# A change to a kernel

A Trainium2 kernel in raw Bass. Each change is traced through the code before it is run; then its result is given, and at the end why.

## The inputs

The reference program's inputs, by name, type and shape:

~~~text
x: float32 [32, 256, 512]
adj: float32 [256, 256]
L0_gnn_wq: float32 [256]
L0_gnn_wk: float32 [256]
L0_gnn_bm: float32 [256]
L1_gnn_W_lang: float32 [512, 512]
L1_gnn_W_grav: float32 [512, 512]
L1_gnn_W_V: float32 [512, 512]
L1_gnn_W_O: float32 [512, 512]
L1_gnn_gate_logit: float32 []
L1_gnn_log_sigma: float32 []
L2_gnn_bias: float32 [512]
L3_gnn_W_lang: float32 [512, 512]
L3_gnn_W_grav: float32 [512, 512]
L3_gnn_W_V: float32 [512, 512]
L3_gnn_W_O: float32 [512, 512]
L3_gnn_gate_logit: float32 []
L3_gnn_log_sigma: float32 []
~~~

## The kernel

This version passes the check below. Parts that the changes do not touch are left out, as marked.

~~~python
from contextlib import ExitStack
import concourse.bass as bass
from concourse import mybir
from concourse.alu_op_type import AluOpType as ALU
F32 = mybir.dt.float32
F32R = mybir.dt.float32r
ACT = mybir.ActivationFunctionType
AX = mybir.AxisListType
P = 128
TILE_ORDER = (2, 0, 1, 3)
U = 512
EPS_LN = 1e-5
EPS_KERNEL = 1e-8
SLOPE = 0.01
DVE_LINKS = 18
def gnn_stack(nc, x, adj, wq, wk, bm, w1l, w1g, w1v, w1o, gate1, sigma1, bias2,
              w3l, w3g, w3v, w3o, gate3, sigma3, out):
    batches, nodes, feats = x.shape
    NT = nodes // P
    FT = feats // P
    TURNS = batches // 2
    x_tiles = x.rearrange("b (t p) n -> p (b t) n", p=P)
    out_tiles = out.rearrange("b (t p) n -> p (b t) n", p=P)
    ctx = ExitStack()
    with ctx:
        def sbuf(name, shape, dtype=F32):
            return ctx.enter_context(nc.sbuf_tensor(name, shape, dtype))
        def sem(name):
            return ctx.enter_context(nc.semaphore(name))
        def sems(name):
            return [sem(f"{name}{s}") for s in range(2)]
# ... lines 32 to 47 left out
        w_lo = [{k: sbuf(f"w{l}{k}_lo", [P, FT, U], F32R) for k in names} for l in range(2)]
        full = [sbuf(f"full{s}", [P, 8, U]) for s in range(2)]
        X = [f[:, 0:2, :] for f in full]
        CUR = [f[:, 2:4, :] for f in full]
        M = [f[:, 4:8, :] for f in full]
        XS = [sbuf(f"xs{s}", [P, 4, U], F32R) for s in range(2)]
        ZS = [sbuf(f"zs{s}", [P, 8, U], F32R) for s in range(2)]
        VS = [sbuf(f"vs{s}", [P, 4, U], F32R) for s in range(2)]
# ... lines 56 to 72 left out
        degm = [sbuf(f"degm{s}", [P, 2, NT]) for s in range(2)]
        rdeg = [sbuf(f"rdeg{s}", [P, 2, NT]) for s in range(2)]
        coef = [sbuf(f"coef{s}", [P, NT]) for s in range(2)]
        psum = [ctx.enter_context(nc.psum_tensor(f"psum{s}", [P, 4, U], F32)) for s in range(2)]
        XH = [t[:, 0:2, :] for t in XS]
        XL = [t[:, 2:4, :] for t in XS]
        def cut(t, a, b, width):
            return t[:, a:b, :].rearrange("p a (c w) -> p (a c) w", w=width)
        HTH = [cut(t, 0, 2, nodes) for t in XS]
        HTL = [cut(t, 2, 4, nodes) for t in XS]
        YTH = [cut(t, 2, 4, nodes) for t in ZS]
        YTL = [cut(t, 4, 6, nodes) for t in ZS]
        VH = [t[:, 0:2, :] for t in VS]
        VL = [t[:, 2:4, :] for t in VS]
        ATT = [[f[:, u, :] for u in (6, 7, 2, 3)] for f in full]
        ATH = [[t[:, u, :] for u in range(4)] for t in VS]
        ATL = [[t[:, u, :] for u in (0, 1, 6, 7)] for t in ZS]
        ZH = [[cut(t, 4 * k, 4 * k + 2, nodes) for k in range(2)] for t in ZS]
        ZL = [[cut(t, 4 * k + 2, 4 * k + 4, nodes) for k in range(2)] for t in ZS]
        KTH = [cut(t, 0, 1, nodes) for t in ZS]
        KTL = [cut(t, 1, 2, nodes) for t in ZS]
        def plain(ap):
            return ap.bitcast(F32)
        def halves(row):
            return row.rearrange("p (t m) -> p t m", m=nodes)
        def squares(row):
            return row.rearrange("p (t m) -> p t m", m=P)
        x_loaded = sems("x_loaded")
        xh_ready = sems("xh_ready")
        xl_ready = sems("xl_ready")
        yt_done = sems("yt_done")
        yth_ready = sems("yth_ready")
        ytl_ready = sems("ytl_ready")
        kmat_ready = sems("kmat_ready")
        kb_done = sems("kb_done")
        dq_ready = sems("dq_ready")
# ... lines 109 to 114 left out
        atl_ready = sems("atl_ready")
        att_sum = sems("att_sum")
        s_done = sems("s_done")
        agg_done = sems("agg_done")
# ... lines 119 to 154 left out
        l2_done = sems("l2_done")
        stored = sems("stored")
        dve_link = sems("dve_link")
        adj_loaded = sem("adj_loaded")
# ... lines 159 to 168 left out
        adj_prep = sem("adj_prep")
        half = [full[0][:, 0:4, :], full[0][:, 4:8, :], full[1][:, 0:4, :], full[1][:, 4:8, :]]
        jobs = [("l", 0, half[0]), ("g", 0, half[1]), ("o", 0, half[3]), ("vo", 0, half[2]),
                ("l", 1, half[1]), ("g", 1, half[0]), ("o", 1, half[3]), ("vo", 1, half[2])]
# ... lines 173 to 176 left out
        adj_nat = half[3][:, 0, :].rearrange("p (t m) -> p t m", m=nodes)
        adj_rhs = full[1][:, 5:7, 0:nodes + 2]
        w2_full = half[3][:, 3, :].rearrange("p (t m) -> p t m", m=nodes)
        scratch = [half[3][:, 1 + t, U - P:U] for t in range(NT)]
        block = ctx.enter_context(nc.Block())
        @block.sync
        def _(sp):
# ... lines 184 to 193 left out
            sp.dma_start(bias2_row[:], bias2.unsqueeze(0).to_broadcast([P, U])).then_inc(small_loaded, 16)
            for l, (g, sg) in enumerate(((gate1, sigma1), (gate3, sigma3))):
                sp.dma_start(gate_in[:, l, 0:1], g.unsqueeze(0).to_broadcast([P, 1])).then_inc(small_loaded, 16)
                sp.dma_start(gate_in[:, l, 1:2], sg.unsqueeze(0).to_broadcast([P, 1])).then_inc(small_loaded, 16)
# ... lines 198 to 204 left out
            def load(s, j):
                sp.dma_start(X[s], x_tiles[:, bass.ds((j * 2 + s) * NT, NT), :]).then_inc(x_loaded[s], 16)
            def store(s, j):
                sp.wait_ge(cur_ready[s], j * 8 + 8)
                sp.dma_start(out_tiles[:, bass.ds((j * 2 + s) * NT, NT), :], CUR[s]).then_inc(stored[s], 16)
            sp.wait_ge(prep_pe, 32)
            load(0, 0)
# ... lines 212 to 220 left out
            for s in range(2):
                sp.wait_ge(stored[s], 16 * TURNS)
        @block.tensor
        def _(pe):
            mm = nc.tensor.matmul
            def product(dst, terms, late=1, wait=None):
                early = [(a[0], a[2]) for a in terms] + [(a[1], a[2]) if late else (a[0], a[3]) for a in terms]
                last = [(a[0], a[3]) if late else (a[1], a[2]) for a in terms]
                for n, (a, b) in enumerate(early):
                    mm(dst, a, b, start=(n == 0), stop=False)
                if wait:
                    pe.wait_ge(*wait)
                for n, (a, b) in enumerate(last):
                    ins = mm(dst, a, b, start=False, stop=(n == len(last) - 1))
                return ins
            def flip(dst, src):
                return mm(dst, src, ident[:], is_transpose=True, start=True, stop=True)
            pe.wait_ge(ident_ready, 1)
            pe.wait_ge(adj_loaded, 16 * 5)
            for c in range(NT):
                for o in range(NT):
                    last = flip(psum[1][:, 3, c * nodes + o * P:c * nodes + (o + 1) * P],
                                adj_nat[:, o, c * P:(c + 1) * P])
            last.then_inc(adj_t_done, 1)
            for q, (kind, l, src) in enumerate(jobs):
                if q == 1:
                    pe.wait_ge(adj_prep, 1)
                for n in needs[q]:
                    pe.wait_ge(w_loaded[n], 16)
                if q >= 2:
                    pe.wait_ge(prep_out, 4 * (q - 1))
                if kind == "vo":
                    pe.wait_ge(prep_out, 4 * q)
                for t in range(FT):
                    dst = psum[q % 2][:, t, :]
# ... lines 256 to 262 left out
            def adj_x(s, j):
                pe.wait_ge(xh_ready[s], j + 1)
                pe.wait_ge(cos_ready[s], j * 2)
                for t in TILE_ORDER:
                    cols = slice(t * P, (t + 1) * P)
                    product(psum[s][:, t, 0:nodes + 2],
                            [(XH[s][:, c, cols], XL[s][:, c, cols], adj_rhs_hi[:, c, :], adj_rhs_lo[:, c, :])
                             for c in range(NT)],
                            late=0, wait=(xl_ready[s], j + 1) if t == TILE_ORDER[0] else None).then_inc(yt_done[s], 1)
            def k_rows(s, j):
                pe.wait_ge(kmat_ready[s], j + 1)
                for t in range(FT):
                    flip(psum[s][:, 2, t * P:(t + 1) * P], squares(M[s][:, 2, :])[:, t, :])
                flip(psum[s][:, 1, 0:P], M[s][:, 3, 0:P]).then_inc(kb_done[s], 1)
            def aggregate(s, j, tiles):
                if 0 in tiles:
                    pe.wait_ge(res_ready[s], j * 8)
                for t in tiles:
                    pe.wait_ge(ath_ready[s], j * 4 + (t + 1))
                    for o, bank in enumerate((3, 0)):
                        for y in (YTH, YTL):
                            mm(psum[s][:, bank, :], y[s][:, t, o * P:(o + 1) * P], ATH[s][t],
                               start=(t == 0 and y is YTH), stop=False)
                    pe.wait_ge(atl_ready[s], j * 4 + (t + 1))
                    for o, bank in enumerate((3, 0)):
                        last = mm(psum[s][:, bank, :], YTH[s][:, t, o * P:(o + 1) * P], ATL[s][t],
                                  start=False, stop=(t == FT - 1))
                        if t == FT - 1:
                            last.then_inc(agg_done[s], 1)
            def softmax_sums(s, j):
                pe.wait_ge(att_sum[s], j * 3 + 3)
                for t in range(FT):
                    last = mm(psum[s][:, 2, t:t + 1], ATT[s][3][:, t * P:(t + 1) * P], ones[:],
                              start=True, stop=True)
                last.then_inc(s_done[s], 1)
            def sum_rows(s, j):
                pe.wait_ge(smat_ready[s], j + 1)
                for t in range(FT):
                    last = flip(psum[s][:, 1, t * P:(t + 1) * P], squares(M[s][:, 3, :])[:, t, :])
                last.then_inc(rb_done[s], 1)
            def transpose_x(s, j, l):
                for n in range(NT):
                    pe.wait_ge(cur_ready[s], j * 8 + (4 * l + n + 1))
                    for d in range(FT):
                        c = (d % 2) * nodes + n * P
                        last = flip(psum[s][:, 1 + d // 2, c:c + P], CUR[s][:, n, d * P:(d + 1) * P])
                        if n == NT - 1 and d % 2:
                            last.then_inc(ht_done[s], 1)
            def project(s, j, l, kind, e):
                if kind == 0 and e == 0:
                    pe.wait_ge(hth_ready[s], j * 4 + (2 * l + 2))
                bank = (3, 0, 1, 2)[2 * kind + e // 2]
                wh, wl = w_hi[l]["lg"[kind]], w_lo[l]["lg"[kind]]
                cols = slice(e * P, (e + 1) * P)
                last = product(psum[s][:, bank, (e % 2) * nodes:(e % 2 + 1) * nodes],
                               [(wh[:, d, cols], wl[:, d, cols], HTH[s][:, d, :], HTL[s][:, d, :])
                                for d in range(FT)],
                               wait=(htl_ready[s], j * 4 + (2 * l + 2)) if kind == 0 and e == 0 else None)
                if e % 2:
                    last.then_inc(z_done[s], 1)
            def gram(s, j, l, kind, n):
                if n == 0:
                    pe.wait_ge(zl_ready[s], j * 8 + (4 * l + 2 * kind + 1))
                    pe.wait_ge(zh_ready[s], j * 8 + (4 * l + 2 * kind + 2))
                zh, zl = ZH[s][kind], ZL[s][kind]
                cols = slice(n * P, (n + 1) * P)
                hi = [(zh[:, e, cols], zh[:, e, :]) for e in range(FT)]
                lo = [p for e in range(FT) for p in ((zh[:, e, cols], zl[:, e, :]), (zl[:, e, cols], zh[:, e, :]))]
                for i, (a, b) in enumerate(hi + lo):
                    if n == 0 and i == len(hi):
                        pe.wait_ge(zl_ready[s], j * 8 + (4 * l + 2 * kind + 2))
                    last = mm(psum[s][:, (3, 1)[kind], n * nodes:(n + 1) * nodes], a, b,
                              start=(i == 0), stop=(i == 3 * FT - 1))
                if n == NT - 1:
                    last.then_inc(gram_done[s], 1)
            def values(s, j, l, n):
                cols = slice(n * P, (n + 1) * P)
                wh, wl = w_hi[l]["vo"], w_lo[l]["vo"]
                product(psum[s][:, 2 * n, :],
                        [(HTH[s][:, d, cols], HTL[s][:, d, cols], wh[:, d, :], wl[:, d, :])
                         for d in range(FT)]).then_inc(v_done[s], 1)
            def norm_rows(s, j, l):
                pe.wait_ge(mat_ready[s], j * 2 + (l + 1))
                pe.wait_ge(vl_ready[s], j * 4 + (2 * l + 1))
                for t in range(4):
                    last = flip(psum[s][:, 0, t * P:(t + 1) * P], squares(M[s][:, 2, :])[:, t, :])
                last.then_inc(bc_done[s], 1)
            def transpose_k(s, j, l, lo_next=None):
                pe.wait_ge(k_ready[s], j * 2 + (l + 1))
                if l == 1 and lo_next is not None:
                    pe.wait_ge(kmat_ready[s], lo_next + 1)
                for m in range(NT):
                    for n in range(NT):
                        last = flip(psum[s][:, 3, m * nodes + n * P:m * nodes + (n + 1) * P],
                                    halves(M[s][:, 0, :])[:, n, m * P:(m + 1) * P])
                last.then_inc(kt_done[s], 1)
            def mix_values(s, j, l, lo_next=None):
                pe.wait_ge(kth_ready[s], j * 2 + (l + 1))
                pe.wait_ge(vl_ready[s], j * 4 + (2 * l + 2))
                for n in range(NT):
                    if n == 1 and lo_next is not None:
                        pe.wait_ge(dq_ready[s], lo_next + 1)
                    cols = slice(n * P, (n + 1) * P)
                    product(psum[s][:, n, :],
                            [(KTH[s][:, m, cols], KTL[s][:, m, cols], VH[s][:, m, :], VL[s][:, m, :])
                             for m in range(NT)],
                            late=0, wait=(ktl_ready[s], j * 2 + (l + 1)) if n == 0 else None).then_inc(kv_done[s], 1)
            def layer2(s, j):
                pe.wait_ge(x2h_ready[s], j * 2 + 2)
                for m in range(NT):
                    cols = slice(m * P, (m + 1) * P)
                    product(psum[s][:, 2 + m, :],
                            [(w2_hi[:, n, cols], w2_lo[:, n, cols], XH[s][:, n, :], XL[s][:, n, :])
                             for n in range(NT)],
                            wait=(x2l_ready[s], j * 2 + 2) if m == 0 else None).then_inc(l2_done[s], 1)
            def first_layer(s, j):
                adj_x(s, j)
                k_rows(s, j)
                aggregate(s, j, (0, 1, 2, 3))
                softmax_sums(s, j)
                sum_rows(s, j)
                transpose_x(s, j, 0)
            def middle_slot(s, js, l, r, jr):
                norm_rows(r, jr, 0)
                for e in range(FT):
                    project(s, js, l, 0, e)
                transpose_k(r, jr, 0)
                project(s, js, l, 1, 0)
                mix_values(r, jr, 0)
                for e in range(1, FT):
                    project(s, js, l, 1, e)
                gram(s, js, l, 0, 0)
                gram(s, js, l, 0, 1)
                layer2(r, jr)
                gram(s, js, l, 1, 0)
                gram(s, js, l, 1, 1)
                values(s, js, l, 0)
                transpose_x(r, jr, 1)
                values(s, js, l, 1)
            def seam_slot(s, js, l, r, jr, jn):
                if jr is not None:
                    norm_rows(r, jr, 1)
                for e in range(3):
                    project(s, js, l, 0, e)
                if jn is not None:
                    adj_x(r, jn)
                project(s, js, l, 0, 3)
                if jr is not None:
                    transpose_k(r, jr, 1, jn)
                if jn is not None:
                    k_rows(r, jn)
                project(s, js, l, 1, 0)
                if jr is not None:
                    mix_values(r, jr, 1, jn)
                project(s, js, l, 1, 1)
                if jn is not None:
                    aggregate(r, jn, (0, 1))
                project(s, js, l, 1, 2)
                project(s, js, l, 1, 3)
                gram(s, js, l, 0, 0)
                gram(s, js, l, 0, 1)
                if jn is not None:
                    aggregate(r, jn, (2, 3))
                gram(s, js, l, 1, 0)
                if jn is not None:
                    softmax_sums(r, jn)
                gram(s, js, l, 1, 1)
                if jn is not None:
                    sum_rows(r, jn)
                values(s, js, l, 0)
                values(s, js, l, 1)
                if jn is not None:
                    transpose_x(r, jn, 0)
            def tail(r, j):
                norm_rows(r, j, 1)
                transpose_k(r, j, 1)
                mix_values(r, j, 1)
            first_layer(0, 0)
            seam_slot(0, 0, 0, 1, None, 0)
            with pe.Fori(0, TURNS - 1) as i:
                middle_slot(1, i, 0, 0, i)
                middle_slot(0, i, 1, 1, i)
                seam_slot(1, i, 1, 0, i, i + 1)
# ... lines 446 to 452 left out
        def _(act):
            def run(dst, src, func=ACT.Copy, **kw):
                return nc.scalar.activation(dst, src, func, **kw)
            act.wait_ge(small_loaded, 16 * 7)
            for l in range(2):
                run(gate_tmp[:, l, 0:1], gate_in[:, l, 0:1], ACT.Exp, scale=-1.0).then_inc(gate_exp, 1)
                run(inv_s2[l][:], gate_in[:, l, 1:2], ACT.Exp, scale=-2.0).then_inc(gate_exp, 1)
            for q, (kind, l, _) in enumerate(jobs):
                if kind == "o":
                    continue
                for t in range(FT):
                    act.wait_ge(prep_pe, 4 * q + t + 1)
                    run(w_hi[l][kind][:, t, :], psum[q % 2][:, t, :]).then_inc(prep_hi, 1)
            def split_x(s, j):
                act.wait_ge(x_loaded[s], j * 16 + 16)
                act.wait_ge(v_done[s], j * 4)
                run(XH[s], X[s]).then_inc(xh_ready[s], 1)
            def split_adj_x(s, j):
                for n, t in enumerate(TILE_ORDER):
                    act.wait_ge(yt_done[s], j * 4 + (n + 1))
                    run(YTH[s][:, t, :], psum[s][:, t, 0:nodes]).then_inc(yth_ready[s], 1)
            def softmax_factors(s, j):
                act.wait_ge(dq_ready[s], j + 1)
                run(a_col[s][:], dq[s][:], ACT.Exp)
                run(b_col[s][:], dq[s][:], ACT.Exp, scale=SLOPE).then_inc(cols_exp[s], 1)
                act.wait_ge(rows_ready[s], j * 2 + 1)
                run(M[s][:, 1, :], M[s][:, 1, :], ACT.Exp, scale=SLOPE - 1.0).then_inc(rows_exp[s], 1)
                act.wait_ge(rows_ready[s], j * 2 + 2)
                run(M[s][:, 0, :], M[s][:, 0, :], ACT.Exp, scale=1.0 - SLOPE).then_inc(rows_exp[s], 1)
            def low_slope(s, j, t):
                if t == 0:
                    act.wait_ge(cols_exp[s], j + 1)
                    act.wait_ge(rows_exp[s], j * 2 + 1)
                if t == 2:
                    act.wait_ge(stored[s], j * 16)
                run(ATT[s][t], M[s][:, 1, :], scale=b_col[s][:, t:t + 1]).then_inc(btmp_ready[s], 1)
            def split_att(s, j, t):
                if t == 0:
                    act.wait_ge(kv_done[s], j * 4)
                act.wait_ge(att_ready[s], j * 4 + (t + 1))
                run(ATH[s][t], ATT[s][t]).then_inc(ath_ready[s], 1)
            def sum_row(s, j):
                act.wait_ge(rb_done[s], j + 1)
                run(M[s][:, 0, :], psum[s][:, 1, :]).then_inc(rrow_ready[s], 1)
            def relu_rows(s, j):
                for o in range(NT):
                    act.wait_ge(scaled_ready[s], j * 2 + (o + 1))
                    run(M[s][:, 1 + o, :], M[s][:, 1 + o, :], ACT.Relu,
                        bias=bm_col[:, o:o + 1]).then_inc(relu_ready[s], 1)
            def split_xt(s, j, l):
                for h in range(2):
                    act.wait_ge(ht_done[s], j * 4 + (2 * l + h + 1))
                    run(XH[s][:, h, :], psum[s][:, 1 + h, :]).then_inc(hth_ready[s], 1)
            def split_z(s, j, l, kind, part):
                act.wait_ge(z_done[s], j * 8 + (4 * l + 2 * kind + part + 1))
                run(ZS[s][:, 4 * kind + part, :],
                    psum[s][:, (3, 0, 1, 2)[2 * kind + part], :]).then_inc(zh_ready[s], 1)
            def split_v(s, j, l, n):
                act.wait_ge(v_done[s], j * 4 + (2 * l + n + 1))
                run(VH[s][:, n, :], psum[s][:, 2 * n, :]).then_inc(vh_ready[s], 1)
            def sq_row(s, j, l):
                act.wait_ge(bc_done[s], j * 2 + (l + 1))
                run(M[s][:, 3, 0:nodes], psum[s][:, 0, nodes:2 * nodes]).then_inc(sqrow_ready[s], 1)
            def gauss(s, j, l):
                act.wait_ge(dist_ready[s], j * 2 + (l + 1))
                m = halves(M[s][:, 1, :])
                for n in range(NT):
                    last = run(m[:, n, :], m[:, n, :], ACT.Exp, scale=inv_s2[l][:], bias=gbias[s][:, n:n + 1])
                last.then_inc(gauss_ready[s], 1)
            def split_kt(s, j, l):
                act.wait_ge(kt_done[s], j * 2 + (l + 1))
                run(ZS[s][:, 0, :], psum[s][:, 3, :]).then_inc(kth_ready[s], 1)
            def split_x2(s, j):
                for n in range(NT):
                    act.wait_ge(cur_ready[s], j * 8 + (2 + n + 1))
                    run(XH[s][:, n, :], CUR[s][:, n, :]).then_inc(x2h_ready[s], 1)
            def attention(s, j, t):
                low_slope(s, j, t)
                low_slope(s, j, t + 1)
                split_att(s, j, t)
                split_att(s, j, t + 1)
            def first_layer(s, j):
                split_x(s, j)
                split_adj_x(s, j)
                softmax_factors(s, j)
                attention(s, j, 0)
                attention(s, j, 2)
                sum_row(s, j)
                relu_rows(s, j)
                split_xt(s, j, 0)
            def middle_slot(s, js, l, r, jr):
                sq_row(r, jr, 0)
                gauss(r, jr, 0)
                split_z(s, js, l, 0, 0)
                split_z(s, js, l, 0, 1)
                split_kt(r, jr, 0)
                split_z(s, js, l, 1, 0)
                split_x2(r, jr)
                split_z(s, js, l, 1, 1)
                split_v(s, js, l, 0)
                split_xt(r, jr, 1)
                split_v(s, js, l, 1)
            def seam_slot(s, js, l, r, jr, jn):
                if jn is not None:
                    split_x(r, jn)
                if jr is not None:
                    sq_row(r, jr, 1)
                    gauss(r, jr, 1)
                split_z(s, js, l, 0, 0)
                if jn is not None:
                    split_adj_x(r, jn)
                split_z(s, js, l, 0, 1)
                if jr is not None:
                    split_kt(r, jr, 1)
                if jn is not None:
                    softmax_factors(r, jn)
                    attention(r, jn, 0)
                split_z(s, js, l, 1, 0)
                split_z(s, js, l, 1, 1)
                if jn is not None:
                    attention(r, jn, 2)
                    sum_row(r, jn)
                    relu_rows(r, jn)
                split_v(s, js, l, 0)
                split_v(s, js, l, 1)
                if jn is not None:
                    split_xt(r, jn, 0)
            def tail(r, j):
                sq_row(r, j, 1)
                gauss(r, j, 1)
                split_kt(r, j, 1)
            first_layer(0, 0)
            seam_slot(0, 0, 0, 1, None, 0)
            with act.Fori(0, TURNS - 1) as i:
                middle_slot(1, i, 0, 0, i)
                middle_slot(0, i, 1, 1, i)
# ... lines 589 to 596 left out
        def _(dve):
# ... lines 598 to 601 left out
            def own(s, j, ins):
                links[s] += 1
                ins.then_inc(dve_link[s], 1)
                dve.wait_ge(dve_link[s], j * DVE_LINKS + links[s])
            def low(dst, src, hi):
                return tt(dst, src, plain(hi), ALU.subtract)
            prep = [0]
            def link(ins):
                prep[0] += 1
                ins.then_inc(prep_link, 1)
                dve.wait_ge(prep_link, prep[0])
# ... lines 613 to 635 left out
            hi = 0
            for q, (kind, l, _) in enumerate(jobs):
                for t in range(FT):
                    src = psum[q % 2][:, t, :]
# ... lines 640 to 646 left out
            def norm_stats(s, j, layer):
                for n in range(NT):
                    dve.wait_ge(res_ready[s], j * 8 + (2 * layer + n + 1))
                    ins = nc.vector.bn_stats(stats[s][:, n, :], CUR[s][:, n, :])
                ins.then_inc(stats_ready[s], 1)
                dve.wait_ge(stats_ready[s], j * 4 + (layer + 1))
                nc.vector.tensor_copy(count[s][:], stats[s][:, 0, 0:1])
                for n in range(NT):
                    ins = nc.vector.bn_aggr(mv[s][:, n, :], stats[s][:, n, :])
                ins.then_inc(mean_ready[s], 1)
                dve.wait_ge(mean_ready[s], j * 4 + (layer + 1))
                ts(veps[s][:], mv[s][:, :, 1], EPS_LN, None, ALU.add).then_inc(var_ready[s], 1)
            def normalise(s, j, layer):
                dve.wait_ge(rstd_ready[s], j * 4 + (layer + 1))
                for n in range(NT):
                    ins = ts(CUR[s][:, n, :], CUR[s][:, n, :], mv[s][:, n, 0:1], rstd[s][:, n:n + 1],
                             ALU.subtract, ALU.mult)
                    ins.then_inc(cur_ready[s], 1)
            def split_adj_x(s, j):
                for n, t in enumerate(TILE_ORDER):
                    dve.wait_ge(yth_ready[s], j * 4 + (n + 1))
                    low(YTL[s][:, t, :], psum[s][:, t, 0:nodes], YTH[s][:, t, :]).then_inc(ytl_ready[s], 1)
                own(s, j, nc.vector.tensor_copy(qk[s][:], psum[s][:, :, nodes:nodes + 2]))
                own(s, j, nc.vector.reduce_max(qmax_col[s][:], qk[s][:, :, 0], AX.X))
                nc.vector.tensor_copy(squares(M[s][:, 2, :]), qk[s][:, :, 1:2].to_broadcast([P, FT, P]))
                nc.vector.tensor_copy(M[s][:, 3, 0:P],
                                      qmax_col[s][:].to_broadcast([P, P])).then_inc(kmat_ready[s], 1)
            def softmax_args(s, j):
                dve.wait_ge(kb_done[s], j + 1)
                own(s, j, nc.vector.reduce_max(qmax[s][:], psum[s][:, 1, 0:P], AX.X))
                ts(dq[s][:], qk[s][:, :, 0], qmax[s][:], None, ALU.subtract).then_inc(dq_ready[s], 1)
                ts(M[s][:, 1, :], psum[s][:, 2, :], qmax[s][:], 0.0, ALU.add,
                   ALU.max).then_inc(rows_ready[s], 1)
                ts(M[s][:, 0, :], psum[s][:, 2, :], qmax[s][:], 0.0, ALU.add,
                   ALU.min).then_inc(rows_ready[s], 1)
            def attention(s, j, t):
                dve.wait_ge(rows_exp[s], j * 2 + 2)
                dve.wait_ge(btmp_ready[s], j * 4 + (t + 1))
                stt(ATT[s][t], M[s][:, 0, :], a_col[s][:, t:t + 1], ATT[s][t],
                    ALU.mult, ALU.max).then_inc(att_ready[s], 1)
            def split_att(s, j, t):
                dve.wait_ge(ath_ready[s], j * 4 + (t + 1))
                low(ATL[s][t], ATT[s][t], ATH[s][t]).then_inc(atl_ready[s], 1)
            def sum_squares(s, j):
                dve.wait_ge(s_done[s], j + 1)
                own(s, j, nc.vector.reciprocal(rsum[s][:], psum[s][:, 2, 0:FT]))
                nc.vector.tensor_copy(squares(M[s][:, 3, :]),
                                      rsum[s][:].unsqueeze(2).to_broadcast([P, FT, P])).then_inc(smat_ready[s], 1)
            def scale_agg(s, j):
                dve.wait_ge(rrow_ready[s], j + 1)
                for o, bank in enumerate((3, 0)):
                    dve.wait_ge(agg_done[s], j * 2 + (o + 1))
                    tt(M[s][:, 1 + o, :], psum[s][:, bank, :], M[s][:, 0, :],
                       ALU.mult).then_inc(scaled_ready[s], 1)
            def add_x(s, j):
                for o in range(NT):
                    dve.wait_ge(relu_ready[s], j * 2 + (o + 1))
                    ins = tt(CUR[s][:, o, :], M[s][:, 1 + o, :], X[s][:, o, :], ALU.add)
                    ins.then_inc(res_ready[s], 1)
            def split_xt(s, j, l):
                for h in range(2):
                    dve.wait_ge(hth_ready[s], j * 4 + (2 * l + h + 1))
                    low(XL[s][:, h, :], psum[s][:, 1 + h, :], XH[s][:, h, :]).then_inc(htl_ready[s], 1)
            def split_z(s, j, l, kind, part):
                dve.wait_ge(zh_ready[s], j * 8 + (4 * l + 2 * kind + part + 1))
                low(ZS[s][:, 4 * kind + 2 + part, :], psum[s][:, (3, 0, 1, 2)[2 * kind + part], :],
                    ZS[s][:, 4 * kind + part, :]).then_inc(zl_ready[s], 1)
            def split_v(s, j, l, n):
                dve.wait_ge(vh_ready[s], j * 4 + (2 * l + n + 1))
                low(VL[s][:, n, :], psum[s][:, 2 * n, :], VH[s][:, n, :]).then_inc(vl_ready[s], 1)
            def cosine_start(s, j, l):
                dve.wait_ge(gram_done[s], j * 4 + (2 * l + 1))
                for n in range(NT):
                    nc.vector.tensor_tensor_reduce(
                        squares(M[s][:, 2, :])[:, n, :], psum[s][:, 3, n * (nodes + P):n * (nodes + P) + P], ident[:],
                        1.0, 0.0, ALU.mult, ALU.add, diag[s][:, 0, n:n + 1])
                own(s, j, stt(halves(M[s][:, 0, :]), halves(psum[s][:, 3, :]), 0.0, adj_off[:],
                              ALU.max, ALU.mult))
                ts(sq_l[s][:], diag[s][:, 0, :], EPS_KERNEL ** 2, None, ALU.max)
            def gauss_start(s, j, l):
                dve.wait_ge(gram_done[s], j * 4 + (2 * l + 2))
                for n in range(NT):
                    ins = nc.vector.tensor_tensor_reduce(
                        squares(M[s][:, 2, :])[:, 2 + n, :], psum[s][:, 1, n * (nodes + P):n * (nodes + P) + P], ident[:],
                        1.0, 0.0, ALU.mult, ALU.add, diag[s][:, 1, n:n + 1])
                own(s, j, ins)
                own(s, j, ts(rnq[s][:, 1, :], diag[s][:, 1, :], -0.5, None, ALU.mult))
                ts(gbias[s][:], rnq[s][:, 1, :], inv_s2[l][:], None, ALU.mult).then_inc(sq_ready[s], 1)
            def norm_squares(s, j, l):
                dve.wait_ge(rn_ready[s], j * 2 + (l + 1))
                nc.vector.tensor_copy(
                    squares(M[s][:, 2, :]),
                    rnq[s][:].rearrange("p a b -> p (a b)").unsqueeze(2).to_broadcast([P, 4, P])
                ).then_inc(mat_ready[s], 1)
            def kernel_rows(s, j, l):
                dve.wait_ge(sqrow_ready[s], j * 2 + (l + 1))
                tt(halves(M[s][:, 1, :]), halves(psum[s][:, 1, :]),
                   M[s][:, 3:4, 0:nodes].to_broadcast([P, NT, nodes]), ALU.add).then_inc(dist_ready[s], 1)
                m = halves(M[s][:, 0, :])
                for n in range(NT):
                    ins = stt(m[:, n, :], psum[s][:, 0, 0:nodes], rnq[s][:, 0, n:n + 1], m[:, n, :],
                              ALU.mult, ALU.mult, accum_out=deg[s][:, 0, n:n + 1])
                ins.then_inc(cos_ready[s], 1)
# ... lines 750 to 765 left out
            def split_kt(s, j, l):
                dve.wait_ge(kth_ready[s], j * 2 + (l + 1))
                low(ZS[s][:, 1, :], psum[s][:, 3, :], ZS[s][:, 0, :]).then_inc(ktl_ready[s], 1)
            def add_kv(s, j, l):
                for n in range(NT):
                    dve.wait_ge(kv_done[s], j * 4 + (2 * l + n + 1))
                    stt(CUR[s][:, n, :], psum[s][:, n, :], rdeg[s][:, 1, n:n + 1], CUR[s][:, n, :],
                        ALU.mult, ALU.add).then_inc(res_ready[s], 1)
            def split_x2(s, j):
                for n in range(NT):
                    dve.wait_ge(x2h_ready[s], j * 2 + (n + 1))
                    low(XL[s][:, n, :], CUR[s][:, n, :], XH[s][:, n, :]).then_inc(x2l_ready[s], 1)
            def add_bias2(s, j):
                for m in range(NT):
                    dve.wait_ge(l2_done[s], j * 2 + (m + 1))
                    tt(CUR[s][:, m, :], psum[s][:, 2 + m, :], bias2_row[:], ALU.add).then_inc(res_ready[s], 1)
            def first_layer(s, j):
                split_adj_x(s, j)
                softmax_args(s, j)
                for t in range(FT):
                    attention(s, j, t)
                    split_att(s, j, t)
                sum_squares(s, j)
                scale_agg(s, j)
                add_x(s, j)
                norm_stats(s, j, 0)
                normalise(s, j, 0)
                split_xt(s, j, 0)
            def middle_slot(s, js, l, r, jr):
                kernel_rows(r, jr, 0)
                kernel_mix(r, jr, 0)
                split_z(s, js, l, 0, 0)
                split_z(s, js, l, 0, 1)
                split_kt(r, jr, 0)
                add_kv(r, jr, 0)
                norm_stats(r, jr, 1)
                split_z(s, js, l, 1, 0)
                normalise(r, jr, 1)
                split_x2(r, jr)
                split_z(s, js, l, 1, 1)
                cosine_start(s, js, l)
                add_bias2(r, jr)
                norm_stats(r, jr, 2)
                normalise(r, jr, 2)
                gauss_start(s, js, l)
                split_v(s, js, l, 0)
                norm_squares(s, js, l)
                split_xt(r, jr, 1)
                split_v(s, js, l, 1)
            def seam_slot(s, js, l, r, jr, jn):
                if jr is not None:
                    kernel_rows(r, jr, 1)
                    kernel_mix(r, jr, 1)
                split_z(s, js, l, 0, 0)
                if jn is not None:
                    end_batch_links(r)
                    split_adj_x(r, jn)
                split_z(s, js, l, 0, 1)
                if jr is not None:
                    split_kt(r, jr, 1)
                if jn is not None:
                    softmax_args(r, jn)
                    attention(r, jn, 0)
                    attention(r, jn, 1)
                if jr is not None:
                    add_kv(r, jr, 1)
                if jn is not None:
                    split_att(r, jn, 0)
                if jr is not None:
                    norm_stats(r, jr, 3)
                if jn is not None:
                    split_att(r, jn, 1)
                if jr is not None:
                    normalise(r, jr, 3)
                split_z(s, js, l, 1, 0)
                split_z(s, js, l, 1, 1)
                if jn is not None:
                    attention(r, jn, 2)
                    attention(r, jn, 3)
                    split_att(r, jn, 2)
                    split_att(r, jn, 3)
                cosine_start(s, js, l)
                if jn is not None:
                    sum_squares(r, jn)
                    scale_agg(r, jn)
                    add_x(r, jn)
                    norm_stats(r, jn, 0)
                gauss_start(s, js, l)
                split_v(s, js, l, 0)
                if jn is not None:
                    normalise(r, jn, 0)
                norm_squares(s, js, l)
                split_v(s, js, l, 1)
                if jn is not None:
                    split_xt(r, jn, 0)
            def end_batch_links(s):
                assert links[s] in (0, DVE_LINKS), links
                links[s] = 0
            def tail(r, j):
                kernel_rows(r, j, 1)
                kernel_mix(r, j, 1)
                split_kt(r, j, 1)
                add_kv(r, j, 1)
                norm_stats(r, j, 3)
                normalise(r, j, 3)
# ... lines 871 to 877 left out
            e = TURNS - 1
            middle_slot(1, e, 0, 0, e)
            middle_slot(0, e, 1, 1, e)
            seam_slot(1, e, 1, 0, e, None)
            tail(1, e)
        @block.gpsimd
        def _(pool):
            nc.gpsimd.memset(ident[:], 0.0).then_inc(zeros_ready, 1)
            pool.wait_ge(zeros_ready, 1)
            nc.gpsimd.affine_select(out=ident[:], in_=ident[:], compare_op=ALU.not_equal, fill=1.0, base=0,
                                    pattern=[[-1, P]], channel_multiplier=1).then_inc(ident_ready, 1)
            def split_x(s, j):
                pool.wait_ge(xh_ready[s], j + 1)
                nc.gpsimd.tensor_tensor(XL[s], X[s], plain(XH[s]), ALU.subtract).then_inc(xl_ready[s], 1)
            def add_att(s, j):
                for t in range(1, FT):
                    pool.wait_ge(atl_ready[s], j * 4 + (t + 1))
                    if t > 1:
                        pool.wait_ge(att_sum[s], j * 3 + (t - 1))
                    nc.gpsimd.tensor_tensor(ATT[s][t], ATT[s][t - 1], ATT[s][t], ALU.add).then_inc(att_sum[s], 1)
            def inverse_std(s, j, layer):
                pool.wait_ge(var_ready[s], j * 4 + (layer + 1))
                nc.gpsimd.tensor_tensor(rstd[s][:], veps[s][:], minus_half[:], ALU.pow).then_inc(rstd_ready[s], 1)
            def inverse_norm(s, j, l):
                pool.wait_ge(sq_ready[s], j * 2 + (l + 1))
                nc.gpsimd.tensor_tensor(rnq[s][:, 0, :], sq_l[s][:], minus_half[:],
                                        ALU.pow).then_inc(rn_ready[s], 1)
            def middle_slot(s, js, l, r, jr):
                inverse_std(r, jr, 1)
                inverse_std(r, jr, 2)
                inverse_norm(s, js, l)
            def seam_slot(s, js, l, r, jr, jn):
                if jn is not None:
                    split_x(r, jn)
                if jr is not None:
                    inverse_std(r, jr, 3)
                if jn is not None:
                    add_att(r, jn)
                    inverse_std(r, jn, 0)
                inverse_norm(s, js, l)
            split_x(0, 0)
            add_att(0, 0)
            inverse_std(0, 0, 0)
            seam_slot(0, 0, 0, 1, None, 0)
            with pool.Fori(0, TURNS - 1) as i:
                middle_slot(1, i, 0, 0, i)
                middle_slot(0, i, 1, 1, i)
                seam_slot(1, i, 1, 0, i, i + 1)
                seam_slot(0, i + 1, 0, 1, i, i + 1)
            e = TURNS - 1
            middle_slot(1, e, 0, 0, e)
            middle_slot(0, e, 1, 1, e)
            seam_slot(1, e, 1, 0, e, None)
            inverse_std(1, e, 3)
_INS = ["x", "adj", "L0_gnn_wq", "L0_gnn_wk", "L0_gnn_bm",
        "L1_gnn_W_lang", "L1_gnn_W_grav", "L1_gnn_W_V", "L1_gnn_W_O", "L1_gnn_gate_logit", "L1_gnn_log_sigma",
        "L2_gnn_bias",
        "L3_gnn_W_lang", "L3_gnn_W_grav", "L3_gnn_W_V", "L3_gnn_W_O", "L3_gnn_gate_logit", "L3_gnn_log_sigma"]
_OUTS = [((32, 256, 512), "float32")]
def kernel(**inputs):
# ... lines 938 to 943 left out
    for name in _INS:
# ... lines 945 to 948 left out
        args.append(nc.dram_tensor(f"in_{name}_dram", a.shape, _mybir.dt.from_np(a.dtype), kind="ExternalInput").ap())
    for i, (shape, dtype) in enumerate(_OUTS):
        dt = _mybir.dt.from_np(_np.dtype(dtype))
        args.append(nc.dram_tensor(f"out_{i}_dram", shape, dt, kind="ExternalOutput").ap())
# ... lines 953 to 956 left out
~~~

## The check

Each version is built for the chip and then run in the instruction-level simulator with its race detector on. The run must end, and the outputs must be finite and agree with the reference within bounds. A version can fail by a data race, a semaphore race, a deadlock, NaN or inf, wrong values, a read of memory that it has not written, or a refusal by the build. The simulator fills memory that was never written with NaN and refuses most reads of bytes that still belong to an earlier tile.

## Change 1, to the kernel above

~~~diff
--- before.py
+++ after.py
@@ -84,7 +84,7 @@
         YTL = [cut(t, 4, 6, nodes) for t in ZS]
         VH = [t[:, 0:2, :] for t in VS]
         VL = [t[:, 2:4, :] for t in VS]
-        ATT = [[f[:, u, :] for u in (6, 7, 2, 3)] for f in full]
+        ATT = [[f[:, u, :] for u in (6, 7, 6, 5)] for f in full]
         ATH = [[t[:, u, :] for u in range(4)] for t in VS]
         ATL = [[t[:, u, :] for u in (0, 1, 6, 7)] for t in ZS]
         ZH = [[cut(t, 4 * k, 4 * k + 2, nodes) for k in range(2)] for t in ZS]
@@ -407,28 +407,28 @@
                 if jn is not None:
                     adj_x(r, jn)
                 project(s, js, l, 0, 3)
+                project(s, js, l, 1, 0)
+                if jn is not None:
+                    k_rows(r, jn)
                 if jr is not None:
                     transpose_k(r, jr, 1, jn)
-                if jn is not None:
-                    k_rows(r, jn)
-                project(s, js, l, 1, 0)
+                project(s, js, l, 1, 1)
                 if jr is not None:
                     mix_values(r, jr, 1, jn)
-                project(s, js, l, 1, 1)
-                if jn is not None:
-                    aggregate(r, jn, (0, 1))
                 project(s, js, l, 1, 2)
                 project(s, js, l, 1, 3)
+                if jn is not None:
+                    aggregate(r, jn, (0, 1))
                 gram(s, js, l, 0, 0)
+                if jn is not None:
+                    aggregate(r, jn, (2, 3))
                 gram(s, js, l, 0, 1)
                 if jn is not None:
-                    aggregate(r, jn, (2, 3))
+                    softmax_sums(r, jn)
                 gram(s, js, l, 1, 0)
                 if jn is not None:
-                    softmax_sums(r, jn)
+                    sum_rows(r, jn)
                 gram(s, js, l, 1, 1)
-                if jn is not None:
-                    sum_rows(r, jn)
                 values(s, js, l, 0)
                 values(s, js, l, 1)
                 if jn is not None:
@@ -471,10 +471,11 @@
                 for n, t in enumerate(TILE_ORDER):
                     act.wait_ge(yt_done[s], j * 4 + (n + 1))
                     run(YTH[s][:, t, :], psum[s][:, t, 0:nodes]).then_inc(yth_ready[s], 1)
-            def softmax_factors(s, j):
+            def softmax_columns(s, j):
                 act.wait_ge(dq_ready[s], j + 1)
                 run(a_col[s][:], dq[s][:], ACT.Exp)
                 run(b_col[s][:], dq[s][:], ACT.Exp, scale=SLOPE).then_inc(cols_exp[s], 1)
+            def softmax_rows(s, j):
                 act.wait_ge(rows_ready[s], j * 2 + 1)
                 run(M[s][:, 1, :], M[s][:, 1, :], ACT.Exp, scale=SLOPE - 1.0).then_inc(rows_exp[s], 1)
                 act.wait_ge(rows_ready[s], j * 2 + 2)
@@ -484,7 +485,7 @@
                     act.wait_ge(cols_exp[s], j + 1)
                     act.wait_ge(rows_exp[s], j * 2 + 1)
                 if t == 2:
-                    act.wait_ge(stored[s], j * 16)
+                    act.wait_ge(att_sum[s], j * 3 + 1)
                 run(ATT[s][t], M[s][:, 1, :], scale=b_col[s][:, t:t + 1]).then_inc(btmp_ready[s], 1)
             def split_att(s, j, t):
                 if t == 0:
@@ -534,7 +535,8 @@
             def first_layer(s, j):
                 split_x(s, j)
                 split_adj_x(s, j)
-                softmax_factors(s, j)
+                softmax_columns(s, j)
+                softmax_rows(s, j)
                 attention(s, j, 0)
                 attention(s, j, 2)
                 sum_row(s, j)
@@ -553,24 +555,28 @@
                 split_xt(r, jr, 1)
                 split_v(s, js, l, 1)
             def seam_slot(s, js, l, r, jr, jn):
+                if jr is not None:
+                    sq_row(r, jr, 1)
                 if jn is not None:
                     split_x(r, jn)
                 if jr is not None:
-                    sq_row(r, jr, 1)
                     gauss(r, jr, 1)
                 split_z(s, js, l, 0, 0)
                 if jn is not None:
                     split_adj_x(r, jn)
                 split_z(s, js, l, 0, 1)
+                if jn is not None:
+                    softmax_columns(r, jn)
                 if jr is not None:
                     split_kt(r, jr, 1)
                 if jn is not None:
-                    softmax_factors(r, jn)
+                    softmax_rows(r, jn)
+                split_z(s, js, l, 1, 0)
+                if jn is not None:
                     attention(r, jn, 0)
-                split_z(s, js, l, 1, 0)
+                    attention(r, jn, 2)
                 split_z(s, js, l, 1, 1)
                 if jn is not None:
-                    attention(r, jn, 2)
                     sum_row(r, jn)
                     relu_rows(r, jn)
                 split_v(s, js, l, 0)
@@ -663,14 +669,20 @@
                              ALU.subtract, ALU.mult)
                     ins.then_inc(cur_ready[s], 1)
             def split_adj_x(s, j):
-                for n, t in enumerate(TILE_ORDER):
+                def lo(n):
+                    t = TILE_ORDER[n]
                     dve.wait_ge(yth_ready[s], j * 4 + (n + 1))
                     low(YTL[s][:, t, :], psum[s][:, t, 0:nodes], YTH[s][:, t, :]).then_inc(ytl_ready[s], 1)
+                lo(0)
+                lo(1)
+                dve.wait_ge(yt_done[s], j * 4 + 4)
                 own(s, j, nc.vector.tensor_copy(qk[s][:], psum[s][:, :, nodes:nodes + 2]))
                 own(s, j, nc.vector.reduce_max(qmax_col[s][:], qk[s][:, :, 0], AX.X))
                 nc.vector.tensor_copy(squares(M[s][:, 2, :]), qk[s][:, :, 1:2].to_broadcast([P, FT, P]))
                 nc.vector.tensor_copy(M[s][:, 3, 0:P],
                                       qmax_col[s][:].to_broadcast([P, P])).then_inc(kmat_ready[s], 1)
+                lo(2)
+                lo(3)
             def softmax_args(s, j):
                 dve.wait_ge(kb_done[s], j + 1)
                 own(s, j, nc.vector.reduce_max(qmax[s][:], psum[s][:, 1, 0:P], AX.X))
@@ -699,6 +711,7 @@
                     tt(M[s][:, 1 + o, :], psum[s][:, bank, :], M[s][:, 0, :],
                        ALU.mult).then_inc(scaled_ready[s], 1)
             def add_x(s, j):
+                dve.wait_ge(stored[s], j * 16)
                 for o in range(NT):
                     dve.wait_ge(relu_ready[s], j * 2 + (o + 1))
                     ins = tt(CUR[s][:, o, :], M[s][:, 1 + o, :], X[s][:, o, :], ALU.add)
@@ -821,29 +834,28 @@
                     end_batch_links(r)
                     split_adj_x(r, jn)
                 split_z(s, js, l, 0, 1)
+                if jn is not None:
+                    softmax_args(r, jn)
                 if jr is not None:
                     split_kt(r, jr, 1)
-                if jn is not None:
-                    softmax_args(r, jn)
+                split_z(s, js, l, 1, 0)
+                if jn is not None:
                     attention(r, jn, 0)
                     attention(r, jn, 1)
                 if jr is not None:
                     add_kv(r, jr, 1)
                 if jn is not None:
-                    split_att(r, jn, 0)
+                    for t in range(2):
+                        split_att(r, jn, t)
+                    for t in range(2, 4):
+                        attention(r, jn, t)
+                split_z(s, js, l, 1, 1)
+                if jn is not None:
+                    for t in range(2, 4):
+                        split_att(r, jn, t)
                 if jr is not None:
                     norm_stats(r, jr, 3)
-                if jn is not None:
-                    split_att(r, jn, 1)
-                if jr is not None:
                     normalise(r, jr, 3)
-                split_z(s, js, l, 1, 0)
-                split_z(s, js, l, 1, 1)
-                if jn is not None:
-                    attention(r, jn, 2)
-                    attention(r, jn, 3)
-                    split_att(r, jn, 2)
-                    split_att(r, jn, 3)
                 cosine_start(s, js, l)
                 if jn is not None:
                     sum_squares(r, jn)
@@ -889,8 +901,8 @@
             def split_x(s, j):
                 pool.wait_ge(xh_ready[s], j + 1)
                 nc.gpsimd.tensor_tensor(XL[s], X[s], plain(XH[s]), ALU.subtract).then_inc(xl_ready[s], 1)
-            def add_att(s, j):
-                for t in range(1, FT):
+            def add_att(s, j, tiles):
+                for t in tiles:
                     pool.wait_ge(atl_ready[s], j * 4 + (t + 1))
                     if t > 1:
                         pool.wait_ge(att_sum[s], j * 3 + (t - 1))
@@ -909,14 +921,16 @@
             def seam_slot(s, js, l, r, jr, jn):
                 if jn is not None:
                     split_x(r, jn)
+                if jn is not None:
+                    add_att(r, jn, (1, 2))
                 if jr is not None:
                     inverse_std(r, jr, 3)
                 if jn is not None:
-                    add_att(r, jn)
+                    add_att(r, jn, (3,))
                     inverse_std(r, jn, 0)
                 inverse_norm(s, js, l)
             split_x(0, 0)
-            add_att(0, 0)
+            add_att(0, 0, (1, 2, 3))
             inverse_std(0, 0, 0)
             seam_slot(0, 0, 0, 1, None, 0)
             with pool.Fori(0, TURNS - 1) as i:
~~~

### Trace

1. The hunks, in order.
 - `ATT` becomes rows (6, 7, 6, 5) of `full`: M rows 2, 3, 2, 1. It was M rows 2 and 3 plus the two CUR rows.
 - PE `seam_slot`: `project(1,0)` and `k_rows` go ahead of `transpose_k`. The `aggregate`, `softmax_sums` and `sum_rows` calls shift among the `project` and `gram` calls.
 - ACT: `softmax_factors` is cut into `softmax_columns` and `softmax_rows`. `low_slope(2)` waits on `att_sum` in place of `stored`. The seam order changes, with `sq_row` ahead of `split_x`.
 - DVE `split_adj_x`: two low parts, a wait `yt_done >= j*4+4`, the qk block that raises `kmat_ready`, then the other two low parts.
 - DVE `add_x` gains the `stored` wait.
 - DVE seam: `softmax_args` goes ahead of `split_kt`; the attention and split calls are regrouped.
 - Pool: `add_att` takes a tile list, split (1,2) and (3,) around `inverse_std(r, jr, 3)`.

2. ATT aliasing. ATT[2] shares row 6 with ATT[0]. Does `low_slope(2)` overwrite ATT[0] while it is still read? At j=0 it waits for `att_sum >= 1`, Pool's add for t=1. That add waits for `atl_ready >= 2`, so both DVE low splits, and the ACT copies before them, are over, and the add has itself read ATT[0]. The `att_sum` wait closes it.

3. ATT[3] is M row 1, the row-factor source. `low_slope(3)` reads and writes the same row in one activation, and `low_slope(2)`, the other late reader, precedes it on ACT with no wait between the two. `low_slope(0)` and `low_slope(1)` are earlier still. DVE `attention` reads M row 0, not row 1, as its shared row. `scale_agg` later writes rows 1 and 2 after `rrow_ready`, which follows `rb_done`, `smat_ready` and `s_done`, so PE has read ATT[3] by then. `sum_squares` overwrites row 3 after `s_done`, and Pool's reads of ATT[1] ended before `att_sum` reached 3. Likely no clash here.

4. CUR and the store. CUR is no longer attention scratch, so the next batch's first write to it is `add_x`, which now waits for `stored >= j*16`. At j=1 the value is 16, the store of batch 0. That store needs `cur_ready >= 8`, met by `normalise(r, jr, 3)`, which stands before `add_x` on DVE. The SP loop order is partly left out, but the old wait sat earlier in the same slot, so the new one asks for nothing sooner. Closed.

5. DVE `split_adj_x`, with TILE_ORDER = (2, 0, 1, 3). `lo(0)` is tile 2, `lo(1)` tile 0, `lo(2)` tile 1, `lo(3)` tile 3. Each reads `psum[s][:, t, 0:nodes]`. The qk copy reads columns 256 and 257 of all four banks, and `dve.wait_ge(yt_done[s], j * 4 + 4)` means PE has written them. So qk itself is complete.

6. What does `kmat_ready` now promise? It used to follow all four low parts, hence all four `yth_ready` waits. Now it follows only tiles 2 and 0. Its waiter is `k_rows`: `pe.wait_ge(kmat_ready[s], j + 1)`, then four flips into `psum[s][:, 2, ...]`, then `flip(psum[s][:, 1, 0:P], M[s][:, 3, 0:P])`. Bank 2 is tile 2, read by `lo(0)` before the signal. Bank 1 is tile 1, which is `lo(2)`, issued after the signal.

7. Is anything else holding that flip back until tile 1 has been read? At s=0, j=0, PE runs `adj_x`, then `k_rows`. Between `kmat_ready` reaching 1 and the bank 1 flip there are only four flips and no wait on `ytl_ready` or `yth_ready`. The first PE wait after it is in `aggregate`. Meanwhile DVE does `low(YTL[0][:, 1, :], psum[0][:, 1, 0:256], YTH[0][:, 1, :])`. Columns 0 to 127 of bank 1 are read by DVE and written by PE with no order. The ACT copy `run(YTH[s][:, t, :], psum[s][:, t, 0:nodes])` for tile 1 is loose too, since DVE waited on `yt_done`, not on `yth_ready >= 3`, before raising `kmat_ready`. The Trainium skill's PSUM page says a PE write and an engine access to one bank and quadrant at once are a collision that hardware does not arbitrate. This stands in `first_layer(0, 0)`, the first pass.

8. Bank 3 has the same fault in a seam slot. `transpose_k(r, jr, 1, jn)` waits for `kmat_ready >= jn+1` and flips into `psum[r][:, 3, :]`, while `lo(3)` reads bank 3 after that signal. `k_rows` in front adds no wait on it.

9. M row 0 in the seam. `transpose_k` reads `halves(M[s][:, 0, :])`. DVE `softmax_args` writes `M[s][:, 0, :]` after `kb_done >= jn+1`, and `k_rows`, which raises it, is now ahead of `transpose_k`. Formerly `split_kt` on DVE, through `kth_ready` and `kt_done`, put the transposes before that write. It now comes after. `kernel_mix` is partly left out, but it lies earlier on DVE and cannot order PE's later reads before `softmax_args`. So the kernel matrix can be overwritten while, or before, PE transposes it: a second unordered pair.

10. Deadlock in the new order? ACT `softmax_columns` needs `dq_ready`, from `softmax_args`, which needs `kb_done`, from `k_rows`, which needs `kmat_ready`; that needs only `yt_done` and the first two `yth_ready`, earlier on ACT. `split_z(1,0)` needs `project(1,1)`, ahead of `mix_values` on PE. `mix_values` needs `kth_ready`, from `split_kt`, before `softmax_rows` on ACT. ACT `attention(0)` then needs `kv_done`, which `mix_values` gives. `low_slope(2)` needs Pool's first add, which needs DVE `split_att` 0 and 1; those stand after `add_kv` and before `attention(2)`. Pool's add for t=2 needs `split_att(2)`, after `split_z(1,1)`, fed by `project(1,3)`. `inverse_std(3)` follows, and `normalise(3)` waits for it later on DVE. No cycle.

11. Semaphores and legality. `att_sum` is raised only by Pool in order, so ACT's wait at j*3+1 has one meaning. The `own` count is unchanged: the same three calls stand in `split_adj_x` and `softmax_args`. No operand is new in kind, and Pool still touches only SBUF.

12. Ranking. The bank 1 pair in `first_layer(0, 0)` comes first and needs no particular timing to be unordered; bank 3 and M row 0 follow in the seam slots. Wrong values could result from these too, but the race detector meets the unordered pair itself. The forecast is a data race between the DVE low-part read of tile 1 (with the ACT copy of that tile) and the PE flip into `psum[s][:, 1, 0:P]`.

Verdict before the run: it fails with a data race (chance of passing: 3 in 100).

### Result

The version failed with a data race.

~~~text
PsumBankConflict: PSUM bank conflict (core 0): DVE READ(psum0) and the earlier Activation READ(psum0) both use PSUM bank 1, partitions 0-31, and nothing orders them: the earlier instruction is Activation instruction #32 and engine DVE is only synchronized with Activation instructions through #31.
Prior Instruction I-2488 : ACT Activation wait:S[yt_done0]>=3 out=[dt.float32r@zs0_set+1280:[[4096, 128], [1, 256]]] in=[dt.float32@psum0_set+512:[[2048, 128], [1, 256]], 0, 1, 0] func=ActivationFunctionType.Copy  update:S[yth_ready0]++1
Current Instruction I-3027 : DVE TensorCopy wait:S[yt_done0]>=4 out=[dt.float32@qk0_set:[[8, 128], [1, 8]]] in=[dt.float32@psum0_set+256:[[2048, 128], [512, 4], [1, 2]]]  update:S[dve_link0]++1
~~~

## Trying a fix

DVE instruction I-3027, the `qk` copy, reads all four banks of `psum0`. ACT instruction #32 (I-2488), which waits for `yt_done0` at 3, is the `YTH` copy of tile 1 in bank 1. The new line `dve.wait_ge(yt_done[s], j * 4 + 4)` orders the copy after PE only; `lo(1)` gives DVE ACT's second copy, through #31. Step 5 checked PE alone. The copy needs four `yth_ready` counts. Steps 7 to 9 name further pairs: the bank 1 flip needs the third `ytl_ready` count, `transpose_k` needs the fourth, and the row 0 write in `softmax_args` needs the previous batch's transposes, `kt_done >= j * 2`. Waits at these users keep the early `kmat_ready` and the new PE order, which moving the low parts or the calls back would undo.

~~~diff
--- before.py
+++ after.py
@@ -274,4 +274,5 @@
                 for t in range(FT):
                     flip(psum[s][:, 2, t * P:(t + 1) * P], squares(M[s][:, 2, :])[:, t, :])
+                pe.wait_ge(ytl_ready[s], j * 4 + 3)
                 flip(psum[s][:, 1, 0:P], M[s][:, 3, 0:P]).then_inc(kb_done[s], 1)
             def aggregate(s, j, tiles):
@@ -351,5 +352,5 @@
                 pe.wait_ge(k_ready[s], j * 2 + (l + 1))
                 if l == 1 and lo_next is not None:
-                    pe.wait_ge(kmat_ready[s], lo_next + 1)
+                    pe.wait_ge(ytl_ready[s], lo_next * 4 + 4)
                 for m in range(NT):
                     for n in range(NT):
@@ -676,5 +677,5 @@
                 lo(0)
                 lo(1)
-                dve.wait_ge(yt_done[s], j * 4 + 4)
+                dve.wait_ge(yth_ready[s], j * 4 + 4)
                 own(s, j, nc.vector.tensor_copy(qk[s][:], psum[s][:, :, nodes:nodes + 2]))
                 own(s, j, nc.vector.reduce_max(qmax_col[s][:], qk[s][:, :, 0], AX.X))
@@ -690,4 +691,5 @@
                 ts(M[s][:, 1, :], psum[s][:, 2, :], qmax[s][:], 0.0, ALU.add,
                    ALU.max).then_inc(rows_ready[s], 1)
+                dve.wait_ge(kt_done[s], j * 2)
                 ts(M[s][:, 0, :], psum[s][:, 2, :], qmax[s][:], 0.0, ALU.add,
                    ALU.min).then_inc(rows_ready[s], 1)
~~~

Four `yth_ready` counts put every ACT copy, and through it every PE product, before the `qk` read. The `ytl_ready` waits close banks 1 and 3. `kt_done` rises twice a batch, so `j * 2` covers the last transposes and asks nothing at batch 0. No cycle appears: both late low parts precede `softmax_args` on DVE, and `transpose_k` needs nothing from it. The remaining risk is a further pair hidden by the long reordering, or one resting on left-out lines. Chance of passing: 86 in 100.

The patched version passed the check.

The run confirms that the patched version passes; it was not run on a chip. The patch cures the fault, with no more order than the shared banks and `M` row 0 need. It gives up the overlap of the `qk` copy with ACT's last two copies, and of the bank 1 flip with `lo(2)`. Placing `lo(2)` before `kmat_ready` could mend bank 1 too. The four waits were not tested one by one.

## Why change 1 failed

The rule comes from the message and the Trainium skill's PSUM page: two engines may not use one bank and quadrant at once, reads against reads included. In the passing kernel all four `yth_ready` waits of the loop stood before the `qk` copy and before `kmat_ready`.

The page measured ScalarE-read with VectorE-read raising the error and returning wrong data, so a chip can be harmed when the two reads overlap; nothing in the failing version keeps them apart.

The trace in hindsight. Right outcome, but by another pair than the one reported. Step 7 found the missing wait ("DVE waited on `yt_done`, not on `yth_ready >= 3`") yet paired the ACT copy with PE's flip. Step 5 checked the qk copy only for data and never against ACT's copies.

Step 12 is false: "The bank 1 pair in `first_layer(0, 0)` comes first". The qk copy precedes `kmat_ready`, so its clash with ACT's copy of tile 1 comes first.

Steps 7, 8 and 9 name further pairs, which no run tested alone. The patched version orders each: `k_rows` waits for the third `ytl_ready` count, `transpose_k` for the fourth, and the row 0 write in `softmax_args` for `kt_done`. Step 9 touched the left-out `kernel_mix` without leaning on it.

To carry over. When a wait on one engine's copy-out is replaced by a wait on the producer, check every bank the next instruction reads against other engines still reading it, because reads of one PSUM bank and quadrant by two engines also collide when they overlap.
